# Graph attention layer, layer norm, ReLU, residual add, second layer norm

A Trainium2 kernel in raw Bass, and a series of changes to it. Each change is traced through the code, then its result is given.

The kernel treats 32 batches, with `every_batch` unrolling the first and last four and looping over the rest four at a time; SP loads two batches ahead and stores two behind. TensorE computes scores, six projection groups, transposed attention blocks and the context, and, the transposes apart, every float32 operand is split into a high and a low float32r part so that three products stand for one. ScalarE makes the high parts, the exponentials, the bias seeds in `ps_proj`, the diagonal seeds in `ps_ctx` and the two normalisations; VectorE makes the low parts apart from `w_lo[SELF]`, masks, statistics and residual; GpSimd makes `w_lo[SELF]`, the triangular masks, the reciprocal roots and the gamma and beta steps. The six groups of a batch rotate over four `ps_proj` banks, and other buffers have one, two or four slots. All order between engines, and between many steps of one engine, comes from semaphores, most of whose wait values `Batch.n` and `Batch.loads` compute from the batch index.

## The reference

~~~python
import numpy as np
import jax
import jax.numpy as jnp
def _softmax(x, axis=-1):
    return jax.nn.softmax(x, axis=axis)
def _gelu(x):
    return jax.nn.gelu(x, approximate=True)
def _silu(x):
    return jax.nn.silu(x)
def _sigmoid(x):
    return jax.nn.sigmoid(x)
def _layernorm(x, axis=-1, eps=1e-05):
    m = jnp.mean(x, axis=axis, keepdims=True)
    v = jnp.var(x, axis=axis, keepdims=True)
    return (x - m) / jnp.sqrt(v + eps)
def _scatter_add(tgt, idx, src, axis=0):
    return tgt.at[idx].add(src)
def _segment_sum(src, seg, n):
    return jax.ops.segment_sum(src, seg, n)
kernel_name = 'mk_adj_resnorm_d1_adj_r2_c05e53'
def setup_inputs(seed: int=0):
    np.random.seed(seed)
    _w = jnp.asarray
    def _rec_inputs():
        import jax
        import jax.numpy as jnp
        _gk = jax.random.key(seed)
        x = -0.0004039 + 1 * jax.random.normal(jax.random.fold_in(_gk, 1), (32, 256, 384), jnp.float32)
        _a = jax.random.bernoulli(jax.random.fold_in(_gk, 2), 0.03125, (32, 256, 256))
        _af = _a.astype(jnp.float32)
        adj = _af
        return (x, adj)
    x, adj = _rec_inputs()
    def _L0_gnn_setup():
        import jax, jax.numpy as jnp
        import numpy as np
        B, L, H = (8, 1024, 384)
        LN_EPS = 1e-12
        key = jax.random.key(seed)
        ks = jax.random.split(key, 10)
        hidden_state = jax.random.normal(ks[0], (B, L, H), dtype=jnp.float32)
        adjacency = jax.random.randint(ks[1], (B, L, L), 0, 2).astype(jnp.float32)
        bound = 1.0 / np.sqrt(H)
        W_left = jax.random.normal(ks[2], (H, H), dtype=jnp.float32) * np.sqrt(2.0 / (H + H))
        b_left = jax.random.uniform(ks[3], (H,), minval=-bound, maxval=bound, dtype=jnp.float32)
        W_self = jax.random.normal(ks[4], (H, H), dtype=jnp.float32) * np.sqrt(2.0 / (H + H))
        b_self = jax.random.uniform(ks[5], (H,), minval=-bound, maxval=bound, dtype=jnp.float32)
        W_right = jax.random.normal(ks[6], (H, H), dtype=jnp.float32) * np.sqrt(2.0 / (H + H))
        b_right = jax.random.uniform(ks[7], (H,), minval=-bound, maxval=bound, dtype=jnp.float32)
        gamma = jnp.ones((H,), dtype=jnp.float32)
        beta = jnp.zeros((H,), dtype=jnp.float32)
        return {'hidden_state': hidden_state, 'adjacency': adjacency, 'W_left': W_left, 'b_left': b_left, 'W_self': W_self, 'b_self': b_self, 'W_right': W_right, 'b_right': b_right, 'gamma': gamma, 'beta': beta}
    _L0_gnn_all = _L0_gnn_setup()
    _L0_gnn_in = {k: v for k, v in _L0_gnn_all.items() if k in ('W_left', 'b_left', 'W_self', 'b_self', 'W_right', 'b_right', 'gamma', 'beta')}
    del _L0_gnn_all
    return {'x': x, 'adj': adj, 'L0_gnn_W_left': _L0_gnn_in['W_left'], 'L0_gnn_b_left': _L0_gnn_in['b_left'], 'L0_gnn_W_self': _L0_gnn_in['W_self'], 'L0_gnn_b_self': _L0_gnn_in['b_self'], 'L0_gnn_W_right': _L0_gnn_in['W_right'], 'L0_gnn_b_right': _L0_gnn_in['b_right'], 'L0_gnn_gamma': _L0_gnn_in['gamma'], 'L0_gnn_beta': _L0_gnn_in['beta']}
def reference(x, adj, L0_gnn_W_left, L0_gnn_b_left, L0_gnn_W_self, L0_gnn_b_self, L0_gnn_W_right, L0_gnn_b_right, L0_gnn_gamma, L0_gnn_beta):
    import jax
    import jax.numpy as jnp
    def _L0_gnn_ref(hidden_state, adjacency, W_left, b_left, W_self, b_self, W_right, b_right, gamma, beta):
        import jax, jax.numpy as jnp
        import numpy as np
        B, L, H = (8, 1024, 384)
        LN_EPS = 1e-12
        h = hidden_state
        d = h.shape[-1]
        n = h.shape[1]
        u = jnp.einsum('bld,bmd->blm', h, h) / jnp.sqrt(jnp.asarray(d, h.dtype))
        p = jax.nn.softmax(u, axis=-1)
        delta = p * adjacency
        attn = delta / (jnp.sum(delta, axis=2, keepdims=True) + 1e-10)
        h_left = jnp.einsum('bld,ed->ble', h, W_left) + b_left
        h_self = jnp.einsum('bld,ed->ble', h, W_self) + b_self
        h_right = jnp.einsum('bld,ed->ble', h, W_right) + b_right
        i = jnp.arange(n)[:, None]
        j = jnp.arange(n)[None, :]
        attn_left = jnp.where(j > i, attn, 0.0)
        attn_right = jnp.where(j < i, attn, 0.0)
        diag_a = jnp.diagonal(attn, axis1=1, axis2=2)
        ctx = jnp.einsum('blm,bmd->bld', attn_left, h_left) + diag_a[..., None] * h_self + jnp.einsum('blm,bmd->bld', attn_right, h_right)
        mu = jnp.mean(ctx, axis=-1, keepdims=True)
        var = jnp.mean(jnp.square(ctx - mu), axis=-1, keepdims=True)
        o = (ctx - mu) / jnp.sqrt(var + LN_EPS) * gamma + beta
        return jax.nn.relu(o)
    x = _layernorm(x + _L0_gnn_ref(x, adj, L0_gnn_W_left, L0_gnn_b_left, L0_gnn_W_self, L0_gnn_b_self, L0_gnn_W_right, L0_gnn_b_right, L0_gnn_gamma, L0_gnn_beta), axis=-1)
    return x
_drawn_inputs = setup_inputs
def setup_inputs(seed=0):
    import zlib
    import numpy as np
    out = dict(_drawn_inputs(seed))
    spreads = {'L0_gnn_gamma': (1.0, 0.2), 'L0_gnn_beta': (0.0, 0.1)}
    factors = {'L0_gnn_b_self': 8.0}
    for name, (base, spread) in spreads.items():
        noise = np.random.default_rng([zlib.crc32(name.encode()), seed]).standard_normal(out[name].shape)
        drawn = base * np.exp(spread * noise) if base else spread * noise
        out[name] = jnp.asarray(drawn.astype(out[name].dtype))
    for name, factor in factors.items():
        out[name] = (out[name] * factor).astype(out[name].dtype)
    return out
~~~

## The kernel

This version passes the check below.

~~~python
from contextlib import ExitStack
import concourse.bass as bass
from concourse import mybir
P = 128
UNROLL = 4
F32 = mybir.dt.float32
F32R = mybir.dt.float32r
ALU = mybir.AluOpType
ACT = mybir.ActivationFunctionType
AX = mybir.AxisListType.X
LN1_EPS = 1e-12
LN2_EPS = 1e-5
SUM_EPS = 1e-10
class Batch:
    def __init__(self, turn, u):
        self.turn, self.u = turn, u
        self.b = UNROLL * turn + u if isinstance(turn, int) else None
    def plus(self, d):
        return Batch(self.turn, self.u + d)
    def exists(self, batches):
        return self.b is None or 0 <= self.b < batches
    def n(self, per, c=0):
        return self.turn * (UNROLL * per) + (self.u * per + c)
    def slot(self, ring):
        return self.u % ring
    def loads(self, ring, c=0):
        return self.turn * (16 * UNROLL // ring) + 16 * (self.u // ring + c)
def every_batch(eng, batches, one):
    turns = batches // UNROLL
    for u in range(UNROLL):
        one(Batch(0, u))
    with eng.Fori(1, turns - 1) as turn:
        for u in range(UNROLL):
            one(Batch(turn, u))
    for u in range(UNROLL):
        one(Batch(turns - 1, u))
def gnn_resnorm(nc, x, x_t, adj, wt_left, b_left, wt_self, b_self, wt_right, b_right, gamma, beta, out):
    BATCHES, L, H = x.shape
    T = L // P
    C = H // P
    assert T == 2 and C == 3 and BATCHES % UNROLL == 0
    SCALE = 1.0 / float(H) ** 0.5
    LEFT, RIGHT, SELF = range(3)
    WARM_UP = 16
    GROUPS = [(LEFT, 0), (RIGHT, 0), (LEFT, 1), (RIGHT, 1), (SELF, 0), (SELF, 1)]
    NG, NSPLIT, PBANKS = 6, 4, 4
    BANK = 512
    ONE = H
    HE = H + 2
    BLOCKS = [(0, 0), (1, 1), (1, 0), (0, 1)]
    FULL, MASK_LEFT, MASK_RIGHT = range(3)
    ATTEND = [
        [(MASK_LEFT, 0, 0), (MASK_RIGHT, 0, 1), (FULL, 2, 2)],
        [(FULL, 3, 1), (MASK_LEFT, 1, 2), (MASK_RIGHT, 1, 3)],
    ]
    with ExitStack() as ctx:
        def sb(name, shape, dt=F32):
            return ctx.enter_context(nc.sbuf_tensor(name, shape, dt))
        def psum(name, shape):
            return ctx.enter_context(nc.psum_tensor(name, shape, F32))
        def sem(name):
            return ctx.enter_context(nc.semaphore(name))
        ident = sb("ident", [P, P])
        zeros = sb("zeros", [P, HE], F32R)
        minus_half = sb("minus_half", [P, 2 * T])
        w_raw = [sb(f"w_raw{w}", [P, C, H]) for w in range(3)]
        w_hi = [sb(f"w_hi{w}", [P, C, H], F32R) for w in range(3)]
        w_lo = [sb(f"w_lo{w}", [P, C, H], F32R) for w in range(3)]
        bias = [sb(f"bias{w}", [P, HE]) for w in range(3)]
        gamma_sb = sb("gamma_sb", [P, H])
        beta_sb = sb("beta_sb", [P, H])
        x_sb = [sb(f"x_sb{i}", [P, T, H]) for i in range(UNROLL)]
        xt_sb = [sb(f"xt_sb{i}", [P, C, L]) for i in range(UNROLL)]
        adj_sb = [sb(f"adj_sb{i}", [P, T, L]) for i in range(UNROLL)]
        xt_hi = [sb(f"xt_hi{i}", [P, C, L], F32R) for i in range(2)]
        xt_lo = [sb(f"xt_lo{i}", [P, C, L], F32R) for i in range(2)]
        z_sum = [sb(f"z_sum{i}", [P, T]) for i in range(2)]
        diag = [sb(f"diag{i}", [P, T]) for i in range(2)]
        y_sb = [sb(f"y_sb{i}", [P, T, H]) for i in range(2)]
        out_sb = [sb(f"out_sb{i}", [P, T, H]) for i in range(2)]
        row_max = sb("row_max", [P, T])
        neg_max = sb("neg_max", [P, T])
        delta = sb("delta", [P, T, L])
        on_diag = sb("on_diag", [P, T, P])
        dt_full = sb("dt_full", [P, 2, T * T, P], F32R)
        dt_left = sb("dt_left", [P, 2, T, P], F32R)
        dt_right = sb("dt_right", [P, 2, T, P], F32R)
        proj_hi = sb("proj_hi", [P, NSPLIT, HE], F32R)
        proj_lo = sb("proj_lo", [P, NSPLIT, HE], F32R)
        stats1 = sb("stats1", [P, T, 6])
        stats2 = sb("stats2", [P, T, 6])
        moments = sb("moments", [P, 2 * T, 2])
        denom = sb("denom", [P, T])
        eps = sb("eps", [P, 2 * T])
        var_eps = sb("var_eps", [P, 2 * T])
        rstd = sb("rstd", [P, 2 * T])
        shift = sb("shift", [P, 2 * T])
        normed = sb("normed", [P, T, H])
        scaled = sb("scaled", [P, T, H])
        shifted = sb("shifted", [P, T, H])
        ps_scores = psum("ps_scores", [P, T, L])
        ps_dt = psum("ps_dt", [P, T * T, P])
        ps_proj = [psum(f"ps_proj{i}", [P, BANK]) for i in range(PBANKS)]
        ps_ctx = psum("ps_ctx", [P, T, BANK])
        x_loaded = [sem(f"x_loaded{i}") for i in range(UNROLL)]
        xt_loaded = [sem(f"xt_loaded{i}") for i in range(UNROLL)]
        adj_loaded = [sem(f"adj_loaded{i}") for i in range(UNROLL)]
        w_loaded = [sem(f"w_loaded{w}") for w in range(3)]
        biases_loaded = sem("biases_loaded")
        vectors_loaded = sem("vectors_loaded")
        stored = [sem(f"stored{i}") for i in range(2)]
        ident_zeroed = sem("ident_zeroed")
        ident_ready = sem("ident_ready")
        minus_half_ready = sem("minus_half_ready")
        zeros_ready = sem("zeros_ready")
        ones_ready = sem("ones_ready")
        moments_ready = sem("moments_ready")
        w_hi_ready = sem("w_hi_ready")
        w_lo_ready = [sem(f"w_lo_ready{w}") for w in range(3)]
        banks_opened = sem("banks_opened")
        scores_ready = sem("scores_ready")
        dt_ready = sem("dt_ready")
        proj_ready = sem("proj_ready")
        ctx_ready = sem("ctx_ready")
        xt_hi_ready = sem("xt_hi_ready")
        neg_max_ready = sem("neg_max_ready")
        exp_ready = sem("exp_ready")
        dt_hi_ready = sem("dt_hi_ready")
        proj_hi_ready = sem("proj_hi_ready")
        proj_seeded = sem("proj_seeded")
        ctx_seeded = sem("ctx_seeded")
        normed_ready = sem("normed_ready")
        out_ready = sem("out_ready")
        xt_lo_ready = sem("xt_lo_ready")
        row_max_ready = sem("row_max_ready")
        delta_ready = sem("delta_ready")
        diag_ready = sem("diag_ready")
        dt_lo_ready = sem("dt_lo_ready")
        proj_lo_ready = sem("proj_lo_ready")
        stats1_ready = sem("stats1_ready")
        moments1_ready = sem("moments1_ready")
        denom_ready = sem("denom_ready")
        eps_ready = sem("eps_ready")
        var_eps_ready = sem("var_eps_ready")
        shift_ready = sem("shift_ready")
        y_ready = sem("y_ready")
        stats2_ready = sem("stats2_ready")
        moments2_ready = sem("moments2_ready")
        triangles_ready = sem("triangles_ready")
        rstd_ready = sem("rstd_ready")
        scaled_ready = [sem(f"scaled_ready{t}") for t in range(T)]
        shifted_ready = [sem(f"shifted_ready{t}") for t in range(T)]
        x_rows = x.rearrange("b (t p) h -> b p t h", p=P)
        xt_rows = x_t.rearrange("b (c p) l -> b p c l", p=P)
        adj_rows = adj.rearrange("b (t p) m -> b p t m", p=P)
        out_rows = out.rearrange("b (t p) h -> b p t h", p=P)
        def bank(at, g):
            assert UNROLL * NG % PBANKS == 0
            return (at.u * NG + g) % PBANKS
        block = ctx.enter_context(nc.Block())
        @block.sync
        def _(sp):
            def load(b, slot):
                sp.dma_start(xt_sb[slot][:], xt_rows[b]).then_inc(xt_loaded[slot], 16)
                sp.dma_start(x_sb[slot][:], x_rows[b]).then_inc(x_loaded[slot], 16)
                sp.dma_start(adj_sb[slot][:], adj_rows[b]).then_inc(adj_loaded[slot], 16)
            sp.dma_start(xt_sb[0][:], xt_rows[0]).then_inc(xt_loaded[0], 16)
            biases = (b_left, b_right, b_self)
            for w, wt in ((LEFT, wt_left), (RIGHT, wt_right), (SELF, wt_self)):
                sp.dma_start(w_raw[w][:], wt.rearrange("(c p) e -> p c e", p=P)).then_inc(w_loaded[w], 16)
                if w == LEFT:
                    for v in range(3):
                        sp.dma_start(bias[v][:, 0:H], biases[v].partition_broadcast(P)).then_inc(biases_loaded, 16)
                    sp.dma_start(adj_sb[0][:], adj_rows[0]).then_inc(adj_loaded[0], 16)
            for to, vector in ((gamma_sb, gamma), (beta_sb, beta)):
                sp.dma_start(to[:], vector.partition_broadcast(P)).then_inc(vectors_loaded, 16)
            sp.dma_start(x_sb[0][:], x_rows[0]).then_inc(x_loaded[0], 16)
            for b in range(1, UNROLL):
                load(b, b)
            def store(at):
                sp.wait_ge(out_ready, at.n(T, T))
                sp.dma_start(out_rows[at.n(1)], out_sb[at.slot(2)][:]).then_inc(stored[at.slot(2)], 16)
            def one(at):
                ahead, behind = at.plus(2), at.plus(-2)
                if behind.exists(BATCHES):
                    if ahead.exists(BATCHES):
                        sp.wait_ge(y_ready, behind.n(T, T))
                        load(ahead.n(1), ahead.slot(UNROLL))
                    store(behind)
            every_batch(sp, BATCHES, one)
            end = Batch(BATCHES // UNROLL, 0)
            store(end.plus(-2))
            store(end.plus(-1))
            for s in stored:
                sp.wait_ge(s, 16 * (BATCHES // 2))
        @block.tensor
        def _(pe):
            def product(to, pairs, seeded):
                passes = [(s[i], m[j]) for s, m in pairs for i, j in ((0, 0), (0, 1), (1, 0))]
                for k, (stationary, moving) in enumerate(passes):
                    mm = nc.tensor.matmul(to, stationary, moving, start=(k == 0 and not seeded),
                                          stop=(k == len(passes) - 1), skip_group_check=seeded)
                return mm
            def xt(at, c, a, b):
                par = at.slot(2)
                return xt_hi[par][:, c, a:b], xt_lo[par][:, c, a:b]
            def scores(at):
                pe.wait_ge(xt_lo_ready, at.n(1, 1))
                if at.b != 0:
                    pe.wait_ge(delta_ready, at.n(1, 0))
                for t in range(T):
                    mm = product(ps_scores[:, t, :], [(xt(at, c, t * P, (t + 1) * P), xt(at, c, 0, L)) for c in range(C)], False)
                mm.then_inc(scores_ready, 1)
            def project(at, g):
                w, t = GROUPS[g]
                if at.b == 0 and t == 0:
                    pe.wait_ge(w_lo_ready[w], 1)
                pe.wait_ge(proj_seeded, at.n(NG, g + 1))
                product(ps_proj[bank(at, g)][:, 0:H],
                        [(xt(at, c, t * P, (t + 1) * P), (w_hi[w][:, c, :], w_lo[w][:, c, :])) for c in range(C)],
                        True).then_inc(proj_ready, 1)
            def turn_delta(at):
                pe.wait_ge(delta_ready, at.n(1, 1))
                if at.b != 0:
                    pe.wait_ge(dt_lo_ready, at.n(1, 0))
                for i, (m, t) in enumerate(BLOCKS):
                    mm = nc.tensor.transpose(ps_dt[:, i, :], delta[:, t, m * P:(m + 1) * P], ident[:])
                mm.then_inc(dt_ready, 1)
            def attend(at, t):
                if t == 0:
                    pe.wait_ge(triangles_ready, at.n(2, 2))
                pe.wait_ge(ctx_seeded, at.n(T, t + 1))
                from_ = (dt_full, dt_left, dt_right)
                for which, blk, g in ATTEND[t]:
                    pe.wait_ge(proj_lo_ready, at.n(NSPLIT, g + 1))
                    hi, lo = (from_[which][:, half, blk, :] for half in range(2))
                    m_hi, m_lo = proj_hi[:, g, :], proj_lo[:, g, :]
                    for s, m in ((hi, m_hi), (hi, m_lo), (lo, m_hi)):
                        mm = nc.tensor.matmul(ps_ctx[:, t, 0:HE], s, m, start=False, stop=True, skip_group_check=True)
                mm.then_inc(ctx_ready, 1)
            pe.wait_ge(zeros_ready, 1)
            for to in (*(p[:, 0:HE] for p in ps_proj), *(ps_ctx[:, t, 0:HE] for t in range(T))):
                mm = nc.tensor.matmul(to, zeros[:, 0:P], zeros[:], start=True, stop=True)
            mm.then_inc(banks_opened, 1)
            pe.wait_ge(ident_ready, 1)
            for _ in range(WARM_UP):
                nc.tensor.transpose(ps_dt[:, 0, :], ident[:], ident[:])
            first = Batch(0, 0)
            scores(first)
            def one(at):
                nxt = at.plus(1)
                project(at, 0)
                project(at, 1)
                turn_delta(at)
                project(at, 2)
                project(at, 3)
                project(at, 4)
                project(at, 5)
                if nxt.exists(BATCHES):
                    scores(nxt)
                for t in range(T):
                    attend(at, t)
            every_batch(pe, BATCHES, one)
        @block.scalar
        def _(act):
            def split_xt(at):
                act.wait_ge(xt_loaded[at.slot(UNROLL)], at.loads(UNROLL, 1))
                nc.scalar.activation(xt_hi[at.slot(2)][:], xt_sb[at.slot(UNROLL)][:], ACT.Copy).then_inc(xt_hi_ready, 1)
            def exps(at):
                act.wait_ge(row_max_ready, at.n(1, 1))
                nc.scalar.activation(neg_max[:], row_max[:], ACT.Copy, scale=-SCALE).then_inc(neg_max_ready, 1)
                act.wait_ge(neg_max_ready, at.n(1, 1))
                for t in range(T):
                    nc.scalar.activation(ps_scores[:, t, :], ps_scores[:, t, :], ACT.Exp, bias=neg_max[:, t:t + 1],
                                         scale=SCALE, accum_out=z_sum[at.slot(2)][:, t:t + 1]).then_inc(exp_ready, 1)
            def seed_proj(at, g):
                w, _ = GROUPS[g]
                if g >= PBANKS:
                    act.wait_ge(proj_lo_ready, at.n(NSPLIT, g - PBANKS + 1))
                elif at.b != 0 and g + 2 < NSPLIT:
                    act.wait_ge(proj_lo_ready, at.n(NSPLIT, g + 2 + 1 - NSPLIT))
                elif at.b != 0:
                    act.wait_ge(ctx_seeded, at.n(T, g + 2 + 1 - NSPLIT - T))
                to = HE if w == SELF else H
                nc.scalar.activation(ps_proj[bank(at, g)][:, 0:to], bias[w][:, 0:to], ACT.Copy).then_inc(proj_seeded, 1)
            def split_proj(at, g):
                act.wait_ge(proj_ready, at.n(NG, g + 1))
                nc.scalar.activation(proj_hi[:, g, 0:H], ps_proj[bank(at, g)][:, 0:H], ACT.Copy).then_inc(proj_hi_ready, 1)
            def split_delta(at):
                act.wait_ge(dt_ready, at.n(1, 1))
                nc.scalar.activation(dt_full[:, 0, :, :], ps_dt[:], ACT.Copy).then_inc(dt_hi_ready, 1)
            def seed_ctx(at, t):
                act.wait_ge(proj_ready, at.n(NG, NSPLIT + t + 1))
                if t == 0:
                    act.wait_ge(diag_ready, at.n(T, T))
                nc.scalar.activation(ps_ctx[:, t, 0:HE], ps_proj[bank(at, NSPLIT + t)][:, 0:HE], ACT.Copy,
                                     scale=diag[at.slot(2)][:, t:t + 1]).then_inc(ctx_seeded, 1)
            def normalise(at):
                act.wait_ge(shift_ready, at.n(1, 1))
                for t in range(T):
                    nc.scalar.activation(normed[:, t, :], ps_ctx[:, t, 0:H], ACT.Identity, bias=shift[:, t:t + 1],
                                         scale=rstd[:, t:t + 1]).then_inc(normed_ready, 1)
            def outputs(at):
                act.wait_ge(shift_ready, at.n(1, 2))
                if at.plus(-2).exists(BATCHES):
                    act.wait_ge(stored[at.slot(2)], at.loads(2, 0))
                for t in range(T):
                    nc.scalar.activation(out_sb[at.slot(2)][:, t, :], y_sb[at.slot(2)][:, t, :], ACT.Identity,
                                         bias=shift[:, T + t:T + t + 1], scale=rstd[:, T + t:T + t + 1]
                                         ).then_inc(out_ready, 1)
            first = Batch(0, 0)
            split_xt(first)
            act.wait_ge(banks_opened, 1)
            act.wait_ge(ones_ready, 1)
            act.wait_ge(w_loaded[LEFT], 16)
            nc.scalar.activation(w_hi[LEFT][:], w_raw[LEFT][:], ACT.Copy).then_inc(w_hi_ready, 1)
            act.wait_ge(biases_loaded, 3 * 16)
            for g in range(PBANKS):
                seed_proj(first, g)
            for w in (RIGHT, SELF):
                act.wait_ge(w_loaded[w], 16)
                nc.scalar.activation(w_hi[w][:], w_raw[w][:], ACT.Copy).then_inc(w_hi_ready, 1)
            exps(first)
            def one(at):
                nxt = at.plus(1)
                before, second = at.plus(-1), at.plus(-2)
                split_proj(at, 0)
                if before.exists(BATCHES):
                    normalise(before)
                split_proj(at, 1)
                split_delta(at)
                seed_proj(at, 4)
                seed_proj(at, 5)
                split_proj(at, 2)
                if nxt.exists(BATCHES):
                    split_xt(nxt)
                    seed_proj(nxt, 0)
                split_proj(at, 3)
                if second.exists(BATCHES):
                    outputs(second)
                seed_ctx(at, 0)
                if nxt.exists(BATCHES):
                    seed_proj(nxt, 1)
                    seed_proj(nxt, 2)
                seed_ctx(at, 1)
                if nxt.exists(BATCHES):
                    seed_proj(nxt, 3)
                    exps(nxt)
            every_batch(act, BATCHES, one)
            end = Batch(BATCHES // UNROLL, 0)
            normalise(end.plus(-1))
            outputs(end.plus(-2))
            outputs(end.plus(-1))
        @block.vector
        def _(dve):
            def split_xt(at):
                dve.wait_ge(xt_hi_ready, at.n(1, 1))
                nc.vector.tensor_tensor(xt_lo[at.slot(2)][:], xt_sb[at.slot(UNROLL)][:],
                                        xt_hi[at.slot(2)][:].bitcast(F32), ALU.subtract).then_inc(xt_lo_ready, 1)
            def maxima(at):
                dve.wait_ge(scores_ready, at.n(1, 1))
                nc.vector.reduce_max(row_max[:], ps_scores[:], AX).then_inc(row_max_ready, 1)
            def deltas(at):
                dve.wait_ge(adj_loaded[at.slot(UNROLL)], at.loads(UNROLL, 1))
                dve.wait_ge(exp_ready, at.n(T, T))
                nc.vector.tensor_tensor(delta[:], ps_scores[:], adj_sb[at.slot(UNROLL)][:], ALU.mult).then_inc(delta_ready, 1)
            def diagonal(at):
                dve.wait_ge(delta_ready, at.n(1, 1))
                for t in range(T):
                    nc.vector.scalar_tensor_tensor(on_diag[:, t, :], delta[:, t, t * P:(t + 1) * P], 1.0, ident[:],
                                                   ALU.mult, ALU.mult, accum_out=diag[at.slot(2)][:, t:t + 1]
                                                   ).then_inc(diag_ready, 1)
            def split_proj(at, g):
                dve.wait_ge(proj_hi_ready, at.n(NSPLIT, g + 1))
                nc.vector.tensor_tensor(proj_lo[:, g, 0:H], ps_proj[bank(at, g)][:, 0:H],
                                        proj_hi[:, g, 0:H].bitcast(F32), ALU.subtract).then_inc(proj_lo_ready, 1)
            def split_delta(at):
                dve.wait_ge(dt_hi_ready, at.n(1, 1))
                nc.vector.tensor_tensor(dt_full[:, 1, :, :], ps_dt[:], dt_full[:, 0, :, :].bitcast(F32),
                                        ALU.subtract).then_inc(dt_lo_ready, 1)
            def context_stats(at, t):
                dve.wait_ge(ctx_ready, at.n(T, t + 1))
                nc.vector.bn_stats(stats1[:, t, :], ps_ctx[:, t, 0:H]).then_inc(stats1_ready, 1)
            def norm_variances(at):
                dve.wait_ge(stats1_ready, at.n(T, T))
                nc.vector.scalar_tensor_tensor(denom[:], z_sum[at.slot(2)][:], SUM_EPS, ps_ctx[:, :, ONE], ALU.mult, ALU.add
                                               ).then_inc(denom_ready, 1)
                for t in range(T):
                    nc.vector.bn_aggr(moments[:, t, :], stats1[:, t, :]).then_inc(moments1_ready, 1)
                dve.wait_ge(denom_ready, at.n(1, 1))
                nc.vector.scalar_tensor_tensor(eps[:, 0:T], denom[:], LN1_EPS, denom[:], ALU.mult, ALU.mult
                                               ).then_inc(eps_ready, 1)
            def norm_var_eps(at, moments1, moments2):
                dve.wait_ge(moments1_ready, moments1)
                if moments2 is not None:
                    dve.wait_ge(moments2_ready, moments2)
                dve.wait_ge(eps_ready, moments1_eps(at))
                nc.vector.tensor_tensor(var_eps[:], moments[:, :, 1], eps[:], ALU.add).then_inc(var_eps_ready, 1)
            def moments1_eps(at):
                return at.n(1, 1)
            def norm_shift(at):
                dve.wait_ge(rstd_ready, at.n(1, 1))
                nc.vector.scalar_tensor_tensor(shift[:], moments[:, :, 0], -1.0, rstd[:], ALU.mult, ALU.mult
                                               ).then_inc(shift_ready, 1)
            def residual(at, t):
                dve.wait_ge(shifted_ready[t], at.n(1, 1))
                if t == 0:
                    dve.wait_ge(x_loaded[at.slot(UNROLL)], at.loads(UNROLL, 1))
                nc.vector.scalar_tensor_tensor(y_sb[at.slot(2)][:, t, :], shifted[:, t, :], 0.0, x_sb[at.slot(UNROLL)][:, t, :],
                                               ALU.max, ALU.add).then_inc(y_ready, 1)
            def residual_stats(at, t):
                dve.wait_ge(y_ready, at.n(T, t + 1))
                nc.vector.bn_stats(stats2[:, t, :], y_sb[at.slot(2)][:, t, :]).then_inc(stats2_ready, 1)
            def residual_moments(at):
                for t in range(T):
                    nc.vector.bn_aggr(moments[:, T + t, :], stats2[:, t, :]).then_inc(moments2_ready, 1)
            def split_weight(w):
                dve.wait_ge(w_hi_ready, w + 1)
                nc.vector.tensor_tensor(w_lo[w][:], w_raw[w][:], w_hi[w][:].bitcast(F32), ALU.subtract
                                        ).then_inc(w_lo_ready[w], 1)
            nc.vector.memset(zeros[:].bitcast(F32), 0.0).then_inc(zeros_ready, 1)
            nc.vector.memset(bias[SELF][:, ONE:ONE + 1], 1.0)
            nc.vector.memset(bias[SELF][:, ONE + 1:HE], 0.0).then_inc(ones_ready, 1)
            nc.vector.memset(proj_hi[:, :, ONE:ONE + 1].bitcast(F32), 1.0)
            nc.vector.memset(proj_hi[:, :, ONE + 1:HE].bitcast(F32), 0.0)
            nc.vector.memset(proj_lo[:, :, ONE:HE].bitcast(F32), 0.0)
            nc.vector.memset(eps[:], LN2_EPS)
            nc.vector.memset(moments[:], 1.0).then_inc(moments_ready, 1)
            first = Batch(0, 0)
            split_xt(first)
            split_weight(LEFT)
            split_weight(RIGHT)
            maxima(first)
            dve.wait_ge(moments_ready, 1)
            deltas(first)
            dve.wait_ge(ident_ready, 1)
            def one(at):
                before, second = at.plus(-1), at.plus(-2)
                nxt = at.plus(1)
                if before.exists(BATCHES):
                    context_stats(before, 1)
                    norm_variances(before)
                    norm_var_eps(before, before.n(T, T), second.n(T, T) if second.exists(BATCHES) else None)
                diagonal(at)
                if before.exists(BATCHES):
                    norm_shift(before)
                split_proj(at, 0)
                split_proj(at, 1)
                split_delta(at)
                if before.exists(BATCHES):
                    residual(before, 0)
                    residual_stats(before, 0)
                split_proj(at, 2)
                if nxt.exists(BATCHES):
                    split_xt(nxt)
                if before.exists(BATCHES):
                    residual(before, 1)
                    residual_stats(before, 1)
                    dve.wait_ge(stats2_ready, before.n(T, T))
                split_proj(at, 3)
                if before.exists(BATCHES):
                    residual_moments(before)
                if nxt.exists(BATCHES):
                    maxima(nxt)
                context_stats(at, 0)
                if nxt.exists(BATCHES):
                    deltas(nxt)
            every_batch(dve, BATCHES, one)
            end = Batch(BATCHES // UNROLL, 0)
            before, second = end.plus(-1), end.plus(-2)
            context_stats(before, 1)
            norm_variances(before)
            norm_var_eps(before, before.n(T, T), second.n(T, T))
            norm_shift(before)
            for t in range(T):
                residual(before, t)
                residual_stats(before, t)
            dve.wait_ge(stats2_ready, before.n(T, T))
            residual_moments(before)
            dve.wait_ge(moments2_ready, before.n(T, T))
            nc.vector.tensor_tensor(var_eps[:], moments[:, :, 1], eps[:], ALU.add).then_inc(var_eps_ready, 1)
            norm_shift(end)
        @block.gpsimd
        def _(pool):
            nc.gpsimd.memset(ident[:], 0.0).then_inc(ident_zeroed, 1)
            nc.gpsimd.memset(minus_half[:], -0.5).then_inc(minus_half_ready, 1)
            pool.wait_ge(ident_zeroed, 1)
            nc.gpsimd.affine_select(out=ident[:], in_=ident[:], compare_op=ALU.not_equal, fill=1.0, base=0,
                                    pattern=[[-1, P]], channel_multiplier=1).then_inc(ident_ready, 1)
            pool.wait_ge(minus_half_ready, 1)
            pool.wait_ge(w_hi_ready, SELF + 1)
            nc.gpsimd.tensor_tensor(w_lo[SELF][:], w_raw[SELF][:], w_hi[SELF][:].bitcast(F32), ALU.subtract
                                    ).then_inc(w_lo_ready[SELF], 1)
            pool.wait_ge(vectors_loaded, 2 * 16)
            def triangles(at):
                blocks = dt_full[:, :, 0:T, :].bitcast(F32).rearrange("p h t l -> p h (t l)")
                for to, sign in ((dt_left, 1), (dt_right, -1)):
                    nc.gpsimd.affine_select(out=to[:].rearrange("p h t l -> p h (t l)"), in_=blocks, compare_op=ALU.is_gt, fill=0.0, base=0,
                                            pattern=[[0, 2], [0, T], [-sign, P]], channel_multiplier=sign
                                            ).then_inc(triangles_ready, 1)
            def power(at):
                pool.wait_ge(var_eps_ready, at.n(1, 1))
                nc.gpsimd.tensor_tensor(rstd[:], var_eps[:], minus_half[:], ALU.pow).then_inc(rstd_ready, 1)
            def gamma_of(at, t):
                pool.wait_ge(normed_ready, at.n(T, t + 1))
                nc.gpsimd.tensor_tensor(scaled[:, t, :], normed[:, t, :], gamma_sb[:], ALU.mult).then_inc(scaled_ready[t], 1)
            def beta_of(at, t):
                pool.wait_ge(scaled_ready[t], at.n(1, 1))
                nc.gpsimd.tensor_tensor(shifted[:, t, :], scaled[:, t, :], beta_sb[:], ALU.add).then_inc(shifted_ready[t], 1)
            def one(at):
                before = at.plus(-1)
                if before.exists(BATCHES):
                    power(before)
                    gamma_of(before, 0)
                    beta_of(before, 0)
                pool.wait_ge(dt_lo_ready, at.n(1, 1))
                if before.exists(BATCHES):
                    gamma_of(before, 1)
                triangles(at)
                if before.exists(BATCHES):
                    beta_of(before, 1)
            every_batch(pool, BATCHES, one)
            end = Batch(BATCHES // UNROLL, 0)
            power(end.plus(-1))
            for t in range(T):
                gamma_of(end.plus(-1), t)
                beta_of(end.plus(-1), t)
            pool.wait_ge(out_ready, end.plus(-2).n(T, T))
            power(end)
_INS = ["x", "x_t", "adj", "L0_gnn_W_left", "L0_gnn_b_left", "L0_gnn_W_self", "L0_gnn_b_self", "L0_gnn_W_right",
        "L0_gnn_b_right", "L0_gnn_gamma", "L0_gnn_beta"]
def kernel(**inputs):
    import numpy as _np
    import concourse.bacc as _bacc
    from concourse import mybir as _mybir
    from concourse.bass_utils import run_bass_kernel_spmd as _run
    nc = _bacc.Bacc("TRN2", target_bir_lowering=False, num_devices=1)
    arrays, args = {}, []
    for name in _INS:
        a = _np.asarray(inputs["x" if name == "x_t" else name])
        a = _np.ascontiguousarray(a.swapaxes(-1, -2) if "_W_" in name or name == "x_t" else a)
        arrays[f"in_{name}"] = a
        args.append(nc.dram_tensor(f"in_{name}", a.shape, _mybir.dt.from_np(a.dtype), kind="ExternalInput").ap())
    shape = arrays["in_x"].shape
    out = nc.dram_tensor("out_dram", shape, _mybir.dt.float32, kind="ExternalOutput").ap()
    gnn_resnorm(nc, *args, out)
    r = _run(nc, [arrays], core_ids=[0])
    return r.results[0]["out_dram"]
~~~

## The check

Each version is built for the chip and then run in the instruction-level simulator with its race detector on. The run must end, and the outputs must be finite and agree with the reference within bounds. A version can fail by a data race (a PSUM bank conflict among them), a semaphore race, a deadlock, NaN or inf, wrong values, a read of memory that it has not written, or a refusal by the build. The simulator fills memory that was never written with NaN and refuses most reads of bytes that still belong to an earlier tile.

## Change 1, to the kernel above

~~~diff
--- before.py
+++ after.py
@@ -165,12 +165,11 @@
                 sp.dma_start(x_sb[slot][:], x_rows[b]).then_inc(x_loaded[slot], 16)
                 sp.dma_start(adj_sb[slot][:], adj_rows[b]).then_inc(adj_loaded[slot], 16)
             sp.dma_start(xt_sb[0][:], xt_rows[0]).then_inc(xt_loaded[0], 16)
-            biases = (b_left, b_right, b_self)
+            for to, vector in ((bias[LEFT], b_left), (bias[RIGHT], b_right), (bias[SELF], b_self)):
+                sp.dma_start(to[:, 0:H], vector.partition_broadcast(P)).then_inc(vectors_loaded, 16)
             for w, wt in ((LEFT, wt_left), (RIGHT, wt_right), (SELF, wt_self)):
                 sp.dma_start(w_raw[w][:], wt.rearrange("(c p) e -> p c e", p=P)).then_inc(w_loaded[w], 16)
                 if w == LEFT:
-                    for v in range(3):
-                        sp.dma_start(bias[v][:, 0:H], biases[v].partition_broadcast(P)).then_inc(biases_loaded, 16)
                     sp.dma_start(adj_sb[0][:], adj_rows[0]).then_inc(adj_loaded[0], 16)
             for to, vector in ((gamma_sb, gamma), (beta_sb, beta)):
                 sp.dma_start(to[:], vector.partition_broadcast(P)).then_inc(vectors_loaded, 16)
@@ -314,7 +313,7 @@
             act.wait_ge(ones_ready, 1)
             act.wait_ge(w_loaded[LEFT], 16)
             nc.scalar.activation(w_hi[LEFT][:], w_raw[LEFT][:], ACT.Copy).then_inc(w_hi_ready, 1)
-            act.wait_ge(biases_loaded, 3 * 16)
+            act.wait_ge(vectors_loaded, 5 * 16)
             for g in range(PBANKS):
                 seed_proj(first, g)
             for w in (RIGHT, SELF):
@@ -491,7 +490,7 @@
             pool.wait_ge(w_hi_ready, SELF + 1)
             nc.gpsimd.tensor_tensor(w_lo[SELF][:], w_raw[SELF][:], w_hi[SELF][:].bitcast(F32), ALU.subtract
                                     ).then_inc(w_lo_ready[SELF], 1)
-            pool.wait_ge(vectors_loaded, 2 * 16)
+            pool.wait_ge(vectors_loaded, 5 * 16)
             def triangles(at):
                 blocks = dt_full[:, :, 0:T, :].bitcast(F32).rearrange("p h t l -> p h (t l)")
                 for to, sign in ((dt_left, 1), (dt_right, -1)):
~~~

The three bias loads move ahead of the weight loads and raise `vectors_loaded` with the gamma and beta loads, and both waits become 5 * 16. Two things are to be checked: whether `vectors_loaded` at 5 * 16 means that every buffer read after either wait has landed, and whether all five loads are issued without depending on work that comes after the scalar engine's wait.

`vectors_loaded` is now raised by five DMAs: three into columns `0:H` of `bias[LEFT]`, `bias[RIGHT]` and `bias[SELF]`, then `gamma_sb` and `beta_sb`. Each adds 16 and no later line raises it, so its final value is 80. Partial completions of several loads on one semaphore can mix, so a lower count would name no particular buffer. Both waits ask for 5 * 16 = 80, the whole total, which is reached only when every engine of all five loads has landed its data. `seed_proj` reads the biases after the scalar wait, and `gamma_of` and `beta_of` read theirs after the GpSimd wait. Columns `ONE:HE` of `bias[SELF]` come from memsets under `ones_ready` and do not overlap `0:H`.

On SP, the three bias loads, the weights, `adj_sb[0]`, gamma and beta are all issued before any `sp.wait_ge`. The first wait SP meets is on `y_ready`, inside `one`, after all of the opening loads. None of these loads therefore depends on the scalar engine, and 80 is always reached.

Verdict: it passes the check.

Result: the version passed the check.

## Change 2, to the kernel above

~~~diff
--- before.py
+++ after.py
@@ -525,7 +525,6 @@
             for t in range(T):
                 gamma_of(end.plus(-1), t)
                 beta_of(end.plus(-1), t)
-            pool.wait_ge(out_ready, end.plus(-2).n(T, T))
             power(end)
 _INS = ["x", "x_t", "adj", "L0_gnn_W_left", "L0_gnn_b_left", "L0_gnn_W_self", "L0_gnn_b_self", "L0_gnn_W_right",
         "L0_gnn_b_right", "L0_gnn_gamma", "L0_gnn_beta"]
~~~

The GpSimd wait on `out_ready` before the final `power(end)` is removed. Two things are to be checked: whether `power(end)` writes `rstd` only after `outputs(end.plus(-2))` has read it, and whether the closing `norm_shift(end)` writes `shift` only after that same `outputs` call has read it.

`power(end)` waits only for `var_eps_ready` at 33 and then writes all four columns of `rstd`. VectorE raises the 33rd count after `residual_moments` of batch 31, which needs `shifted_ready`, which goes back through `beta_of`, `gamma_of` and `normed_ready` to `normalise` of batch 31. On the scalar queue `normalise(end.plus(-1))` stands before `outputs(end.plus(-2))`, so this chain proves `normalise` finished and says nothing of `outputs` for batch 30.

That `outputs` reads `rstd[:, T + t:T + t + 1]`, columns 2 and 3. It waits for `shift_ready` at 32 and for `stored[0]` at 240, the store of batch 28, so it can still be pending when batch 31's values arrive in `rstd`. No semaphore orders its first read before the write: a data race on `rstd`.

`norm_shift(end)` waits for `rstd_ready` at 33, raised by `power(end)`, and overwrites `shift`, which the same `outputs` reads as bias. It inherits the same gap and is a second fault. It is met later, because `power(end)` must complete before it can start.

Verdict: it fails with a data race.

Result: the version failed with a data race.

~~~text
RaceCondition: Single-core race (core 0)
WRITE(rstd) without proper synchronization with prior op READ(rstd) which is Activation instruction #672, but this WRITE is only synchronized with Activation instructions through #671.
Prior Instruction I-2331 : ACT Activation wait:S[stored0]>=240 out=[dt.float32@out_sb0_set:[[768, 128], [1, 384]]] in=[dt.float32@y_sb0_set:[[768, 128], [1, 384]], dt.float32@shift_set+2:[[4, 128], [1, 1]], dt.float32@rstd_set+2:[[4, 128], [1, 1]], 0] func=ActivationFunctionType.Identity  update:S[out_ready]++1
Current Instruction I-3213 :  PL TensorTensor wait:S[var_eps_ready]>=33 out=[dt.float32@rstd_set:[[4, 128], [1, 4]]] in=[dt.float32@var_eps_set:[[4, 128], [1, 4]], dt.float32@minus_half_set:[[4, 128], [1, 4]]] op=AluOpType.pow  update:S[rstd_ready]++1
~~~

## Change 3, on top of change 1

~~~diff
--- before.py
+++ after.py
@@ -106,7 +106,6 @@
         xt_loaded = [sem(f"xt_loaded{i}") for i in range(UNROLL)]
         adj_loaded = [sem(f"adj_loaded{i}") for i in range(UNROLL)]
         w_loaded = [sem(f"w_loaded{w}") for w in range(3)]
-        biases_loaded = sem("biases_loaded")
         vectors_loaded = sem("vectors_loaded")
         stored = [sem(f"stored{i}") for i in range(2)]
         ident_zeroed = sem("ident_zeroed")
@@ -490,7 +489,7 @@
             pool.wait_ge(w_hi_ready, SELF + 1)
             nc.gpsimd.tensor_tensor(w_lo[SELF][:], w_raw[SELF][:], w_hi[SELF][:].bitcast(F32), ALU.subtract
                                     ).then_inc(w_lo_ready[SELF], 1)
-            pool.wait_ge(vectors_loaded, 5 * 16)
+            pool.wait_ge(vectors_loaded, 2 * 16)
             def triangles(at):
                 blocks = dt_full[:, :, 0:T, :].bitcast(F32).rearrange("p h t l -> p h (t l)")
                 for to, sign in ((dt_left, 1), (dt_right, -1)):
~~~

The unused `biases_loaded` is removed, and the GpSimd wait on `vectors_loaded` drops from 5 * 16 to 2 * 16. Two things are to be checked: whether `gamma_sb` and `beta_sb` have landed, by some chain of waits, before `gamma_of` and `beta_of` read them, and whether a wait for 2 * 16 is sound on a semaphore that five loads raise.

`gamma_of` reads `gamma_sb` after waiting for `normed_ready`, and `beta_of` reads `beta_sb` after `scaled_ready[t]`, which `gamma_of` raises. `normed_ready` is raised only by `normalise` on the scalar engine. Earlier on that queue stands `act.wait_ge(vectors_loaded, 5 * 16)`, and 80 is the total of the five loads. No `normalise` can start before all five have landed, so both reads are covered through `normed_ready`, without help from the GpSimd wait.

A count of 32 could by itself be made up of increments from any of the five loads, the biases first among them, and would prove nothing about gamma or beta. GpSimd, however, first passes `pool.wait_ge(w_hi_ready, SELF + 1)`, a count of 3. The scalar engine raises `w_hi_ready` once for LEFT before its wait for 80 and for RIGHT and SELF after it. The third increment therefore shows that `vectors_loaded` has already reached 80 and is final. The wait for 32 passes on a settled value and never blocks.

Verdict: it passes the check.

Result: the version passed the check.

## Change 4, to the kernel above

This one passes the check and is taken as given; later changes start from it.

~~~diff
--- before.py
+++ after.py
@@ -67,6 +67,8 @@
         w_hi = [sb(f"w_hi{w}", [P, C, H], F32R) for w in range(3)]
         w_lo = [sb(f"w_lo{w}", [P, C, H], F32R) for w in range(3)]
         bias = [sb(f"bias{w}", [P, HE]) for w in range(3)]
+        pick_rows = sb("pick_rows", [P, P], F32R)
+        bias_rows = [sb(f"bias_rows{w}", [P, HE], F32R) for w in range(3)]
         gamma_sb = sb("gamma_sb", [P, H])
         beta_sb = sb("beta_sb", [P, H])
         x_sb = [sb(f"x_sb{i}", [P, T, H]) for i in range(UNROLL)]
@@ -113,6 +115,7 @@
         ident_ready = sem("ident_ready")
         minus_half_ready = sem("minus_half_ready")
         zeros_ready = sem("zeros_ready")
+        pick_zeroed = sem("pick_zeroed")
         ones_ready = sem("ones_ready")
         moments_ready = sem("moments_ready")
         w_hi_ready = sem("w_hi_ready")
~~~

## Change 5, on top of change 4

~~~diff
--- before.py
+++ after.py
@@ -47,6 +47,7 @@
     BANK = 512
     ONE = H
     HE = H + 2
+    HALF = 32
     BLOCKS = [(0, 0), (1, 1), (1, 0), (0, 1)]
     FULL, MASK_LEFT, MASK_RIGHT = range(3)
     ATTEND = [
@@ -130,7 +131,8 @@
         exp_ready = sem("exp_ready")
         dt_hi_ready = sem("dt_hi_ready")
         proj_hi_ready = sem("proj_hi_ready")
-        proj_seeded = sem("proj_seeded")
+        bias_hi_ready = sem("bias_hi_ready")
+        bias_lo_ready = sem("bias_lo_ready")
         ctx_seeded = sem("ctx_seeded")
         normed_ready = sem("normed_ready")
         out_ready = sem("out_ready")
@@ -218,7 +220,17 @@
                 w, t = GROUPS[g]
                 if at.b == 0 and t == 0:
                     pe.wait_ge(w_lo_ready[w], 1)
-                pe.wait_ge(proj_seeded, at.n(NG, g + 1))
+                if at.b == 0 and t == 0:
+                    pe.wait_ge(bias_lo_ready, w + 1)
+                if g >= PBANKS:
+                    pe.wait_ge(proj_lo_ready, at.n(NSPLIT, g - PBANKS + 1))
+                elif at.b != 0 and g + 2 < NSPLIT:
+                    pe.wait_ge(proj_lo_ready, at.n(NSPLIT, g + 2 + 1 - NSPLIT))
+                elif at.b != 0:
+                    pe.wait_ge(ctx_seeded, at.n(T, g + 2 + 1 - NSPLIT - T))
+                to = HE if w == SELF else H
+                nc.tensor.matmul(ps_proj[bank(at, g)][:, 0:to], pick_rows[:], bias_rows[w][:, 0:to], start=True, stop=False,
+                                 skip_group_check=True)
                 product(ps_proj[bank(at, g)][:, 0:H],
                         [(xt(at, c, t * P, (t + 1) * P), (w_hi[w][:, c, :], w_lo[w][:, c, :])) for c in range(C)],
                         True).then_inc(proj_ready, 1)
@@ -276,16 +288,6 @@
                 for t in range(T):
                     nc.scalar.activation(ps_scores[:, t, :], ps_scores[:, t, :], ACT.Exp, bias=neg_max[:, t:t + 1],
                                          scale=SCALE, accum_out=z_sum[at.slot(2)][:, t:t + 1]).then_inc(exp_ready, 1)
-            def seed_proj(at, g):
-                w, _ = GROUPS[g]
-                if g >= PBANKS:
-                    act.wait_ge(proj_lo_ready, at.n(NSPLIT, g - PBANKS + 1))
-                elif at.b != 0 and g + 2 < NSPLIT:
-                    act.wait_ge(proj_lo_ready, at.n(NSPLIT, g + 2 + 1 - NSPLIT))
-                elif at.b != 0:
-                    act.wait_ge(ctx_seeded, at.n(T, g + 2 + 1 - NSPLIT - T))
-                to = HE if w == SELF else H
-                nc.scalar.activation(ps_proj[bank(at, g)][:, 0:to], bias[w][:, 0:to], ACT.Copy).then_inc(proj_seeded, 1)
             def split_proj(at, g):
                 act.wait_ge(proj_ready, at.n(NG, g + 1))
                 nc.scalar.activation(proj_hi[:, g, 0:H], ps_proj[bank(at, g)][:, 0:H], ACT.Copy).then_inc(proj_hi_ready, 1)
@@ -293,6 +295,8 @@
                 act.wait_ge(dt_ready, at.n(1, 1))
                 nc.scalar.activation(dt_full[:, 0, :, :], ps_dt[:], ACT.Copy).then_inc(dt_hi_ready, 1)
             def seed_ctx(at, t):
+                if at.b != 0:
+                    act.wait_ge(normed_ready, at.n(T, t + 1 - T))
                 act.wait_ge(proj_ready, at.n(NG, NSPLIT + t + 1))
                 if t == 0:
                     act.wait_ge(diag_ready, at.n(T, T))
@@ -314,12 +318,12 @@
             first = Batch(0, 0)
             split_xt(first)
             act.wait_ge(banks_opened, 1)
-            act.wait_ge(ones_ready, 1)
+            act.wait_ge(ones_ready, 3)
             act.wait_ge(w_loaded[LEFT], 16)
             nc.scalar.activation(w_hi[LEFT][:], w_raw[LEFT][:], ACT.Copy).then_inc(w_hi_ready, 1)
             act.wait_ge(biases_loaded, 3 * 16)
-            for g in range(PBANKS):
-                seed_proj(first, g)
+            for w in range(3):
+                nc.scalar.activation(bias_rows[w][:], bias[w][:], ACT.Copy).then_inc(bias_hi_ready, 1)
             for w in (RIGHT, SELF):
                 act.wait_ge(w_loaded[w], 16)
                 nc.scalar.activation(w_hi[w][:], w_raw[w][:], ACT.Copy).then_inc(w_hi_ready, 1)
@@ -332,22 +336,15 @@
                     normalise(before)
                 split_proj(at, 1)
                 split_delta(at)
-                seed_proj(at, 4)
-                seed_proj(at, 5)
                 split_proj(at, 2)
                 if nxt.exists(BATCHES):
                     split_xt(nxt)
-                    seed_proj(nxt, 0)
                 split_proj(at, 3)
                 if second.exists(BATCHES):
                     outputs(second)
                 seed_ctx(at, 0)
-                if nxt.exists(BATCHES):
-                    seed_proj(nxt, 1)
-                    seed_proj(nxt, 2)
                 seed_ctx(at, 1)
                 if nxt.exists(BATCHES):
-                    seed_proj(nxt, 3)
                     exps(nxt)
             every_batch(act, BATCHES, one)
             end = Batch(BATCHES // UNROLL, 0)
@@ -422,8 +419,13 @@
                 nc.vector.tensor_tensor(w_lo[w][:], w_raw[w][:], w_hi[w][:].bitcast(F32), ALU.subtract
                                         ).then_inc(w_lo_ready[w], 1)
             nc.vector.memset(zeros[:].bitcast(F32), 0.0).then_inc(zeros_ready, 1)
-            nc.vector.memset(bias[SELF][:, ONE:ONE + 1], 1.0)
-            nc.vector.memset(bias[SELF][:, ONE + 1:HE], 0.0).then_inc(ones_ready, 1)
+            nc.vector.memset(pick_rows[:].bitcast(F32), 0.0).then_inc(pick_zeroed, 1)
+            for w in range(3):
+                nc.vector.memset(bias[w][:, ONE:ONE + 1], 1.0)
+                nc.vector.memset(bias[w][:, ONE + 1:HE], 0.0).then_inc(ones_ready, 1)
+            dve.wait_ge(pick_zeroed, 1)
+            for row in (0, HALF):
+                nc.vector.memset(pick_rows[row:row + 1, :].bitcast(F32), 1.0)
             nc.vector.memset(proj_hi[:, :, ONE:ONE + 1].bitcast(F32), 1.0)
             nc.vector.memset(proj_hi[:, :, ONE + 1:HE].bitcast(F32), 0.0)
             nc.vector.memset(proj_lo[:, :, ONE:HE].bitcast(F32), 0.0)
@@ -432,6 +434,10 @@
             first = Batch(0, 0)
             split_xt(first)
             split_weight(LEFT)
+            dve.wait_ge(bias_hi_ready, 3)
+            for w in range(3):
+                low = bias_rows[w][HALF:2 * HALF, :]
+                nc.vector.tensor_tensor(low, bias[w][HALF:2 * HALF, :], low.bitcast(F32), ALU.subtract).then_inc(bias_lo_ready, 1)
             split_weight(RIGHT)
             maxima(first)
             dve.wait_ge(moments_ready, 1)
~~~

The bias now enters `ps_proj` by a matmul of `pick_rows` with `bias_rows` in place of `seed_proj`, and `seed_ctx` gains a wait on `normed_ready`. Two things are to be checked: whether the `normed_ready` count covers the preceding batch's read of `ps_ctx` and can always be reached, and whether `pick_rows` and `bias_rows` are final before the bias matmuls read them.

`normalise` raises `normed_ready` once for each t, so batch b - 1 brings it to 2b - 1 with t = 0 and to 2b with t = 1. `seed_ctx(at, t)` waits for `at.n(T, t + 1 - T)`, which is 2b + t - 1: exactly the increment of the read of the same half of `ps_ctx`. `normalise(before)` stands earlier on the same scalar queue. It needs `shift_ready`, which goes back over `power` and the statistics to `attend(before, 1)`, and none of these needs batch b's `seed_ctx`. The count is always reached.

`pick_rows` is zeroed, VectorE waits for `pick_zeroed`, and rows 0 and 32 are set to one. Those memsets stand many instructions before the subtractions that raise `bias_lo_ready`, on a queue that is strict FIFO.

The three `bias_rows` are copied under `bias_hi_ready`; VectorE waits for 3 before rewriting partitions 32 to 63 with the low parts. In batch 0 TensorE waits for `bias_lo_ready` at `w + 1` before each weight's first group, so both operands are final. The bank waits of `seed_proj` stand with the same counts in `project`, so a bias matmul overwrites a `ps_proj` bank after its earlier group has been read.

Verdict: it passes the check.

Result: the version passed the check.
